# Transformer block: normalised cross-attention, masked softmax attention, routed expert layers

A Trainium2 kernel in raw Bass, and a series of changes to it. Each change is traced through the code, then its result is given.

The cross-attention loop walks 8 batches of 1601 context rows in six parts, which gives `PER` = 13 chunks of up to 128 rows per batch and 104 chunks in all. For each chunk PE forms scores in PSUM, and DVE and AC turn them into weights in one of two `tt` slots: 1 + s for positive s and 1/(1 + |s|) otherwise. DVE splits `tt` into `sh` and `sl_` for the value matmuls of `pv`, Pool sums `tt` into `dacc`, and `tail` sums `dacc` over partitions and divides by it. Each engine has one semaphore; `mark` returns the count an instruction will bring it to, and the lists `t_free`, `sd_free`, `s_free`, `sc_free`, `vv_free` and others carry those counts to the next user of a slot. A second attention and the expert layers follow.

## The inputs

The reference program's inputs, by name, type and shape:

~~~text
x: float32 [8, 64, 512]
ctx_1024: float32 [8, 1601, 512]
L0_xattn_Wq: float32 [512, 512]
L0_xattn_bq: float32 [512]
L0_xattn_Wk: float32 [512, 512]
L0_xattn_bk: float32 [512]
L0_xattn_Wv: float32 [512, 512]
L0_xattn_bv: float32 [512]
L0_xattn_Wo: float32 [512, 512]
L0_xattn_bo: float32 [512]
L0_attn_Wk: float32 [512, 64]
L0_attn_Wv: float32 [512, 64]
L0_attn_Wq: float32 [8, 512, 64]
L0_attn_Wp: float32 [512, 512]
L0_attn_bp: float32 [512]
L0_ffn_rW: float32 [512, 8]
L0_ffn_rb: float32 [8]
L0_ffn_W1: float32 [8, 512, 2048]
L0_ffn_b1: float32 [8, 2048]
L0_ffn_W2: float32 [8, 2048, 512]
L0_ffn_b2: float32 [8, 512]
L0_ffn_sW1: float32 [2, 512, 2048]
L0_ffn_sb1: float32 [2, 2048]
L0_ffn_sW2: float32 [2, 2048, 512]
L0_ffn_sb2: float32 [2, 512]
~~~

## The kernel

This version passes the check below. Parts that the changes do not touch are left out, as marked.

~~~python
from contextlib import ExitStack
import concourse.bass as bass
from concourse import mybir
F32 = mybir.dt.float32
F32R = mybir.dt.float32r
BF16 = mybir.dt.bfloat16
U32 = mybir.dt.uint32
I32 = mybir.dt.int32
ALU = mybir.AluOpType
ACT = mybir.ActivationFunctionType
AX = mybir.AxisListType
P = 128
D = 512
NB = 8
NQ = 64
SKV = 1601
PARTS = [(0, 256), (256, 256), (512, 256), (768, 256), (1024, 256), (1280, 321)]
NPT = len(PARTS)
WID = 322
EPS = 1e-5
XSCALE = float(32) ** -0.5
ASCALE = float(512) ** -0.5
NE = 8
HID = 2048
class Engine:
    def __init__(self, name, sem):
        self.name, self.sem, self.n, self.ops, self.seen = name, sem, 0, [], {}
    def wait(self, *marks):
        for m in marks:
            if m is None:
                continue
            sem, value = m
            if self.seen.get(id(sem), 0) >= value:
                continue
            self.seen[id(sem)] = value
            self.ops.append(lambda e, sem=sem, value=value: e.wait_ge(sem, value))
    def do(self, fn):
        self.ops.append(fn)
    def mark(self, fn):
        self.n += 1
        sem = self.sem
        self.ops.append(lambda e: fn(e).then_inc(sem, 1))
        return (sem, self.n)
    def when(self, cond):
        self.outer = self.ops
        self.ops = []
        self.outer.append((cond, self.ops))
    def always(self):
        self.ops = self.outer
    def emit(self, e, ops=None):
        for op in self.ops if ops is None else ops:
            if isinstance(op, tuple):
                with e.If(op[0]()):
                    self.emit(e, op[1])
            else:
                op(e)
class Landing:
    def __init__(self, sem):
        self.sem, self.n = sem, 0
    def load(self, q, dst, src):
        self.n += 16
        sem = self.sem
        q.do(lambda e: e.dma_start(dst, src).then_inc(sem, 16))
        return (sem, self.n)
def build(nc, x, ctx0, ctx1, ctx2, ctx3, ctx4, ctx5, wq, bq, wk, bk, wv, bv, wo, bo, ak, av, aq, ap_, abp, rw, rb,
          w1, b1, w2, b2, out):
    ctxs = [ctx0, ctx1, ctx2, ctx3, ctx4, ctx5]
    st = ExitStack()
    with st:
        def sb(name, shape, dt=F32):
            return st.enter_context(nc.sbuf_tensor(name, shape, dt))
        def sem(name):
            return st.enter_context(nc.semaphore(name))
        PE, DVE, AC, PL, SP = (Engine(n, sem("done_" + n)) for n in ("pe", "dve", "act", "pool", "sp"))
        def landing(name):
            return Landing(sem("load_" + name))
        bank = [st.enter_context(nc.psum_tensor(f"bank{i}", [P, 512], F32)) for i in range(8)]
        sc2 = None
        NR = 9
# ... lines 80 to 108 left out
        def sb1(name, shape, dt=F32):
            return part1.enter_context(nc.sbuf_tensor(name, shape, dt))
# ... lines 111 to 125 left out
        qbl = sb1("qbl", [P, 2, 4, 256], F32R)
        tt = sb1("tt", [P, 2, 1024])
        sh = sb1("sh", [P, 2, 1024], F32R)
        sl_ = sb1("sl", [P, 2, 1024], F32R)
        sel = sb1("sel", [P, 4, P])
        wkt = tt[:, :, :].rearrange("p a (c n) -> p (a c) n", c=2)
        wvt = qc
        dacc = xn[:, :, :].rearrange("p (a c) n -> p a (c n)", a=2)
        cU = xT[:, 0, :].rearrange("p (a g q) -> p a g q", a=2, g=4)
        rden = xT[:, 1, 0:256]
# ... lines 136 to 142 left out
        def load_ctx(i):
            b, s = divmod(i, NPT)
            n = PARTS[s][1]
            ctx_loaded[i] = c_ctx[i % 2].load(SP, ctxt[:, i % 2, 0:4 * n], ctxs[s][b])
        load_ctx(0)
# ... lines 148 to 195 left out
        def layernorm(src, srcs_ready, ident_ready, banks, bank_free, between=None):
# ... lines 197 to 202 left out
            AC.wait(m, m_eps)
            m = AC.mark(lambda e: e.activation(sd[:], mv[:, :, 1], ACT.Sqrt, bias=epsb[:, 0:1]))
            DVE.wait(m)
            m = DVE.mark(lambda e: e.reciprocal(rstd[:], sd[:]))
            DVE.wait(m)
            ms = []
            for t in range(4):
                ms.append(DVE.mark(lambda e, t=t: e.tensor_scalar(xn[:, t, :], src[:, t, :], mv[:, t, 0:1],
                                                                  rstd[:, t:t + 1], ALU.subtract, ALU.mult)))
            if between is not None:
                between()
            PE.wait(ident_ready)
            done = []
            for c in range(4):
# ... lines 217 to 225 left out
                E = (AC, DVE)[c % 2]
                E.wait(m)
                if E is AC:
                    done.append(E.mark(lambda e, c=c: e.copy(xT[:, c, :], banks[c][:])))
                else:
                    done.append(E.mark(lambda e, c=c: e.tensor_copy(xT[:, c, :], banks[c][:])))
            return done, ms
        def split(hi, lo, src, ready, E_lo):
            AC.wait(*ready)
            mh = AC.mark(lambda e: e.copy(hi, src))
            E_lo.wait(*ready, mh)
            ml_ = E_lo.mark(lambda e: e.tensor_tensor(lo, src, hi.bitcast(F32), ALU.subtract))
            return mh, ml_
        _, m_wks = split(wkh[:], wkl[:], wkt, [m_wk], DVE)
        cx_ready = {}
        cx_free = [None, None]
        def split_ctx(i):
            s, u = i % NPT, i % 2
            n = PARTS[s][1]
            src = ctxt[:, u, 0:4 * n].rearrange("p (c k) -> p c k", c=4)
            mh, ml_ = split(cxh[:, u, :, 0:n], cxl[:, u, :, 0:n], src,
                            [ctx_loaded[i], cx_free[u], m_pad], PL)
            cx_ready[i] = (mh, ml_)
            if i + 2 < NPT * NB:
                SP.wait(ml_)
                load_ctx(i + 2)
        pj = [bank[0], bank[1]]
        pj_free = [None, None]
        pj_n = [0]
        scb = [(bank[2], bank[3]), (bank[4], bank[5])]
        po = (bank[6], bank[7])
        kT_free = [None, None]
        vv_free = [None, None]
        k_ready, v_ready = {}, {}
        t_free = [None, None]
        sd_free = [None, None]
        dacc_m = [None]
        s_free = [None, None]
        def take_pj():
            i = pj_n[0] % 2
            pj_n[0] += 1
            return i
        def proj_steps(i):
            b, s = divmod(i, NPT)
            n = PARTS[s][1]
            u = i % 2
            nn_ = n + n % 2
            three = lambda h, l: ((h, 0), (h, 1), (l, 0))
            steps = []
            def kstep(g):
                def run():
                    j = take_pj()
                    PE.wait(pj_free[j], m_wks, *cx_ready[i])
                    for c in range(4):
                        for x_, (w_, lo_) in enumerate(three(wkh, wkl)):
                            mv_ = (cxh, cxl)[lo_]
                            f = lambda e, c=c, w_=w_, mv_=mv_, x_=x_: e.matmul(
                                pj[j][:, 0:nn_], w_[:, c, g * P:(g + 1) * P], mv_[:, u, c, 0:nn_],
                                start=(c == 0 and x_ == 0), stop=(c == 3 and x_ == 2))
                            m = PE.mark(f) if (c == 3 and x_ == 2) else PE.do(f)
                    AC.wait(m, kT_free[u], m_sm)
                    mh = AC.mark(lambda e: e.activation(kh[:, u, g, 0:n], pj[j][:, 0:n], ACT.Identity,
                                                        bias=bkt[:, g:g + 1]))
                    DVE.wait(mh, kT_free[u])
                    k_ready[i, g] = pj_free[j] = DVE.mark(lambda e: e.scalar_tensor_tensor(
                        kl[:, u, g, 0:n], pj[j][:, 0:n], bkt[:, g:g + 1], kh[:, u, g, 0:n].bitcast(F32),
                        ALU.add, ALU.subtract))
                return run
            def vstep(k):
                kn = min(P, n - k * P)
                def run():
                    j = take_pj()
                    PE.wait(pj_free[j], m_wvs, *cx_ready[i])
                    for c in range(4):
                        for x_, (w_, lo_) in enumerate(three(cxh, cxl)):
                            mv_ = (wvh, wvl)[lo_]
                            f = lambda e, c=c, w_=w_, mv_=mv_, x_=x_: e.matmul(
                                pj[j][0:kn, :], w_[:, u, c, k * P:k * P + kn], mv_[:, c, :],
                                start=(c == 0 and x_ == 0), stop=(c == 3 and x_ == 2))
                            m = PE.mark(f) if (c == 3 and x_ == 2) else PE.do(f)
                    if k == (n + P - 1) // P - 1:
                        cx_free[u] = m
                    AC.wait(m, vv_free[u])
                    mh = AC.mark(lambda e: e.copy(vh[0:kn, u, k, :], pj[j][0:kn, :]))
                    DVE.wait(mh, vv_free[u])
                    v_ready[i, k] = pj_free[j] = DVE.mark(lambda e: e.tensor_tensor(
                        vl[0:kn, u, k, :], pj[j][0:kn, :], vh[0:kn, u, k, :].bitcast(F32), ALU.subtract))
                return run
            return [kstep(g) for g in range(4)] + [vstep(k) for k in range((n + P - 1) // P)]
        chunks = [(b * NPT + s, k, min(P, PARTS[s][1] - k * P)) for b in range(NB) for s in range(NPT)
                  for k in range((PARTS[s][1] + P - 1) // P)]
        PER = len(chunks) // NB
        s_ready = {}
        qb_ready = {}
        qb_free = [None, None]
        def batch_queries(b):
            y = b % 2
            for h in range(4):
                r = slice(32 * h, 32 * h + 32)
                AC.wait(*q_done, m_q0, qb_free[y])
                mh = AC.mark(lambda e, h=h, r=r: e.copy(qbh[r, y, :, 64 * h:64 * h + 64],
                                                        qc[r, :, 64 * b:64 * b + 64]))
                DVE.wait(mh, qb_free[y], m_q0)
                m = DVE.mark(lambda e, h=h, r=r: e.tensor_tensor(
                    qbl[r, y, :, 64 * h:64 * h + 64], qc[r, :, 64 * b:64 * b + 64],
                    qbh[r, y, :, 64 * h:64 * h + 64].bitcast(F32), ALU.subtract))
            qb_ready[b] = (mh, m)
        def scores(n):
            i, k, kn = chunks[n]
            u, w, b = i % 2, n % 2, i // NPT
            lo, hi = scb[w]
            PE.wait(*sc_free[w], *qb_ready[b])
            for g in range(4):
                PE.wait(k_ready[i, g])
                tgt = (lo, hi)[g // 2][0:kn, 256 * (g % 2):256 * (g % 2) + 256]
                for x_, (k_, q_) in enumerate(((kh, qbh), (kh, qbl), (kl, qbh))):
                    f = lambda e, g=g, tgt=tgt, k_=k_, q_=q_, x_=x_: e.matmul(
                        tgt, k_[:, u, g, k * P:k * P + kn], q_[:, b % 2, g, :], start=(x_ == 0), stop=(x_ == 2))
                    m = PE.mark(f) if (g % 2 and x_ == 2) else PE.do(f)
                if g % 2:
                    hb = g // 2
                    r = slice(512 * hb, 512 * hb + 512)
                    pb_ = (lo, hi)[hb]
                    DVE.wait(m, t_free[w], sd_free[w])
                    mt = DVE.mark(lambda e, r=r, pb_=pb_: e.tensor_scalar(tt[0:kn, w, r], pb_[0:kn, :], -1.0, 0.0,
                                                                         ALU.mult, ALU.max))
            if n % PER == PER - 1:
                qb_free[b % 2] = m
            if k == (PARTS[i % NPT][1] + P - 1) // P - 1:
                kT_free[u] = m
            AC.wait(mt)
            ml = AC.mark(lambda e: e.activation(tt[0:kn, w, :], tt[0:kn, w, :], ACT.Ln, bias=1.0))
            AC.wait(ml)
            me = AC.mark(lambda e: e.activation(tt[0:kn, w, :], tt[0:kn, w, :], ACT.Exp, scale=-1.0))
            return n, me
        def finish(n, me):
            i, k, kn = chunks[n]
            w = n % 2
            DVE.wait(me)
            for hb in range(2):
                r = slice(512 * hb, 512 * hb + 512)
                pb_ = scb[w][hb]
                mm = DVE.mark(lambda e, r=r, pb_=pb_: e.scalar_tensor_tensor(
                    tt[0:kn, w, r], pb_[0:kn, :], 0.0, tt[0:kn, w, r], ALU.max, ALU.add))
                sc_free[w][hb] = mm
            DVE.wait(mm, s_free[w])
            mh = DVE.mark(lambda e: e.tensor_copy(sh[0:kn, w, :], tt[0:kn, w, :]))
            DVE.wait(mh)
            t_free[w] = s_ready[n] = DVE.mark(lambda e: e.tensor_tensor(
                sl_[0:kn, w, :], tt[0:kn, w, :], sh[0:kn, w, :].bitcast(F32), ALU.subtract))
        def pv(n):
            i, k, kn = chunks[n]
            u, w = i % 2, n % 2
            first, last = n % PER == 0, n % PER == PER - 1
            PE.wait(s_ready[n], v_ready[i, k])
            if first:
                PE.wait(*po_free)
            for g in range(4):
                for x_, (v_, s_) in enumerate(((vh, sh), (vh, sl_), (vl, sh))):
                    f = lambda e, g=g, v_=v_, s_=s_, x_=x_: e.matmul(
                        po[g // 2][:, 256 * (g % 2):256 * (g % 2) + 256],
                        v_[0:kn, u, k, g * P:(g + 1) * P], s_[0:kn, w, 256 * g:256 * g + 256],
                        start=(first and g % 2 == 0 and x_ == 0), stop=(last and g % 2 == 1 and x_ == 2),
                        skip_group_check=True)
                    m = PE.mark(f) if (g == 3 and x_ == 2) else PE.do(f)
            s_free[w] = m
            y = (n // PER) % 2
            PL.wait(s_ready[n], dacc_m[0])
            if first:
                PL.wait(dacc_free[y])
                dacc_m[0] = PL.mark(lambda e: e.tensor_copy(dacc[0:kn, y, :], tt[0:kn, w, :]))
            else:
                dacc_m[0] = PL.mark(lambda e: e.tensor_tensor(dacc[0:kn, y, :], dacc[0:kn, y, :], tt[0:kn, w, :],
                                                              ALU.add))
            sd_free[w] = dacc_m[0]
            if k == (PARTS[i % NPT][1] + P - 1) // P - 1:
                vv_free[u] = m
            return m
        x2_ready = [None] * 4
        def batch_out(b, m):
            y = b % 2
            md = dacc_m[0]
            for hb, E in ((0, DVE), (1, AC)):
                E.wait(m, cU_free[y])
                src = po[hb][:, :].rearrange("p (g h q) -> p g h q", g=2, h=4)
                for h in range(4):
                    r = slice(32 * h, 32 * h + 32)
                    cp = (lambda e, o, i_: e.copy(o, i_)) if E is AC else (lambda e, o, i_: e.tensor_copy(o, i_))
                    f = lambda e, cp=cp, r=r, h=h, src=src, hb=hb: cp(e, cU[r, y, 2 * hb:2 * hb + 2, :],
                                                                      src[r, :, h, :])
                    mm = E.mark(f)
                po_free[hb] = mm
            def tail():
                j = take_pj()
                PE.wait(pj_free[j], md, m_sel)
                dv = dacc[:, y, :].rearrange("p (g h q) -> p g h q", g=4, h=4)
                for h in range(4):
                    f = lambda e, h=h: e.matmul(pj[j][:, 0:256], sel[:, h, :], dv[:, :, h, :],
                                                start=(h == 0), stop=(h == 3))
                    m = PE.mark(f) if h == 3 else PE.do(f)
                dacc_free[y] = m
                DVE.wait(m, cT_free[0] if y == 0 else None)
                pj_free[j] = m = DVE.mark(lambda e: e.reciprocal(rden, pj[j][:, 0:256]))
                DVE.wait(m, *po_free_of)
                m = DVE.mark(lambda e: e.tensor_tensor(cU[:, y, :, :], cU[:, y, :, :],
                                                       rden.rearrange("p (g q) -> p g q", g=4), ALU.mult))
                DVE.wait(m, m_sm)
                m = DVE.mark(lambda e: e.tensor_tensor(cT[:, :, 64 * y:64 * y + 64], cU[:, y, :, :], bvt[:],
                                                       ALU.add))
                cU_free[y] = m
                return m
            def tail2(m):
                if b % 2:
                    t = b // 2
                    i2 = take_pj()
                    PE.wait(pj_free[i2], m, m_wo)
                    for kk in range(4):
                        f = lambda e, kk=kk: e.matmul(pj[i2][:], cT[:, kk, :], wot[:, kk, :],
                                                      start=(kk == 0), stop=(kk == 3))
                        mo = PE.mark(f) if kk == 3 else PE.do(f)
                    cT_free[0] = mo
                    DVE.wait(mo, m_xr)
                    x2_ready[t] = pj_free[i2] = DVE.mark(lambda e: e.tensor_tensor(
                        xres[:, t, :], pj[i2][:], xres[:, t, :], ALU.add))
            po_free_of = list(po_free)
            tail = (tail, tail2)
            return tail
        split_ctx(0)
        first_steps = proj_steps(0)
        m_wvs = None
        def first_keys():
            nonlocal m_wvs
            for _ in range(4):
                first_steps.pop(0)()
            _, m_wvs = split(wvh[:], wvl[:], wvt[:], [m_wv], DVE)
        ln1, _ = layernorm(xres, [m_x] * 4, m_id, bank[2:6], [None] * 4, first_keys)
# ... lines 462 to 465 left out
        m_bqs = DVE.mark(lambda e: e.tensor_scalar(bqs[:], bqt[:], XSCALE, None, ALU.mult))
        AC.wait(m_bqs, m_wvs)
        AC.do(lambda e: e.preload_act_table_set("natural_log_exp_and_others"))
        PE.wait(m_wq)
        q_done = []
        for g in range(4):
            bk_ = bank[(6, 7, 2, 3)[g]]
            if g > 1:
                PE.wait(ln1[g - 2])
            for c in range(4):
                PE.wait(ln1[c])
                f = lambda e, g=g, c=c, bk_=bk_: e.matmul(bk_[:], wqt[:, c, g * P:(g + 1) * P], xT[:, c, :],
                                                          start=(c == 0), stop=(c == 3))
                m = PE.mark(f) if c == 3 else PE.do(f)
            AC.wait(m)
            q_done.append(AC.mark(lambda e, g=g, bk_=bk_: e.activation(qc[:, g, :], bk_[:], ACT.Identity,
                                                                      bias=bqs[:, g:g + 1], scale=XSCALE)))
        m_xT1 = m
        SP.wait(m)
        m_wo = c_wo.load(SP, wot[:], wo)
        for t in range(4):
            m_xr = DVE.mark(lambda e, t=t: e.tensor_tensor(xres[:, t, :], xres[:, t, :], bot[:], ALU.add))
        batch_queries(0)
        po_free = [q_done[0], q_done[1]]
        sc_free = [[q_done[2], q_done[3]], [ln1[2], ln1[3]]]
        dacc_free = [m_xT1, m_xT1]
        cU_free = [m_xT1, m_xT1]
        cT_free = [m_xT1]
        nparts = NPT * NB
        tail = mt_ = None
        prev = None
        nn = 0
        for i in range(nparts):
            steps = proj_steps(i + 1) if i + 1 < nparts else []
            nk = (PARTS[i % NPT][1] + P - 1) // P
            for k in range(nk):
                take = (len(steps) + nk - k - 1) // (nk - k)
                now = scores(nn)
                if k == 1 and i + 2 < nparts:
                    split_ctx(i + 2)
                if nn % PER == 8 and i // NPT + 1 < NB:
                    batch_queries(i // NPT + 1)
                if prev is not None:
                    finish(*prev)
                for _ in range(take):
                    steps.pop(0)()
                if tail is not None and nn % PER == 2:
                    mt_ = tail[0]()
                if tail is not None and nn % PER == 4:
                    tail[1](mt_)
                    tail = None
                if prev is not None:
                    m = pv(prev[0])
                    if prev[0] % PER == PER - 1:
                        tail = batch_out(chunks[prev[0]][0] // NPT, m)
                prev = now
                nn += 1
        finish(*prev)
        m = pv(prev[0])
        tail = batch_out(NB - 1, m)
        tail[1](tail[0]())
        part1.close()
        NBLK = 15
        regs = {}
        p1_end = x2_ready[3]
        ln2, _ = layernorm(xres, x2_ready, m_id, bank[2:6], [sc_free[0][0], sc_free[0][1], sc_free[1][0], sc_free[1][1]])
        ring = sb("ring", [P, NR, 2048])
        ring_land = [landing(f"ring{i}") for i in range(NR)]
        ring_free = {}
        units = [("s", e, q, kind) for e in (8, 9) for q in range(4) for kind in (0, 1)]
        units += [("r", k, q, kind) for k in range(NBLK) for kind in (0, 1) for q in range(4)]
        number = {u: n for n, u in enumerate(units)}
        loaded = {}
        def load_unit(u):
            n = number[u]
            what, k, q, kind = u
            SP.wait(ring_free[units[n - NR]] if n >= NR else p1_end)
            src = (w1, w2)[kind]
            land = ring_land[n % NR]
            if what == "s":
                loaded[u] = land.load(SP, ring[:, n % NR, :], src[k, q])
            else:
                land.n += 16
                SP.do(lambda e: e.dma_start(ring[:, n % NR, :], src[regs["e", k], q]).then_inc(land.sem, 16))
                loaded[u] = (land.sem, land.n)
        part2 = ExitStack()
        def sb2(name, shape, dt=F32):
            return part2.enter_context(nc.sbuf_tensor(name, shape, dt))
        aqt = sb2("aqt", [P, 4, D])
        apt = sb2("apt", [P, 4, D])
        K2 = sb2("K2", [64, D])[:]
# ... lines 557 to 580 left out
        for h in range(8):
# ... lines 582 to 587 left out
            E = (AC, DVE)[h % 2]
            E.wait(m)
            dst = Q2v[:, :, h, :]
            src = bank[bi][0:64, :].rearrange("p (b t) -> p b t", b=8)
            if E is AC:
                mq2[h] = bfree[bi] = E.mark(lambda e, dst=dst, src=src: e.copy(dst, src))
            else:
# ... lines 595 to 622 left out
        for bp in range(4):
# ... lines 624 to 627 left out
            m = bfree[2 + bp] = DVE.mark(lambda e, sl=sl, ps=ps: e.scalar_tensor_tensor(
                sl, ps, ASCALE, mask[:].unsqueeze(1).to_broadcast([P, 8, 64]), ALU.mult, ALU.add))
            DVE.wait(m)
            m = DVE.mark(lambda e, sl=sl, a8=a8: e.tensor_reduce(mx[:, a8], sl, AX.X, ALU.max))
# ... lines 632 to 634 left out
            AC.wait(m)
            mp_.append(AC.mark(lambda e, sl=sl: e.activation(sl, sl, ACT.Exp)))
        mn_ = []
        for bp in range(4):
            sl = sm[:, 512 * bp:512 * bp + 512].rearrange("p (a s) -> p a s", s=64)
            a8 = slice(8 * bp, 8 * bp + 8)
            DVE.wait(mp_[bp])
            m = DVE.mark(lambda e, sl=sl, a8=a8: e.tensor_reduce(rs[:, a8], sl, AX.X, ALU.add))
            DVE.wait(m)
            m = DVE.mark(lambda e, a8=a8: e.reciprocal(rs[:, a8], rs[:, a8]))
# ... lines 645 to 663 left out
        for b in range(8):
# ... lines 665 to 669 left out
            E = (DVE, AC)[b % 2]
            E.wait(m)
            pv4 = bank[bi][:].rearrange("p (h x t) -> p h x t", h=4, x=2)
            for h2 in range(2):
                q = slice(64 * h2, 64 * h2 + 64)
                dst, src = oTv[q, :, 64 * b:64 * b + 64], pv4[q, :, h2, :]
                if E is AC:
                    m = E.mark(lambda e, dst=dst, src=src: e.copy(dst, src))
                else:
# ... lines 679 to 682 left out
        for t in range(4):
            m = DVE.mark(lambda e, t=t: e.tensor_tensor(xres[:, t, :], xres[:, t, :], bpt[:], ALU.add))
        DVE.wait(m)
        for t in range(4):
# ... lines 687 to 692 left out
            DVE.wait(m)
            m = DVE.mark(lambda e, t=t, bi=bi: e.tensor_tensor(xres[:, t, :], bank[bi][:], xres[:, t, :], ALU.add))
            bfree[bi] = m
            x3_ready.append(m)
# ... lines 697 to 700 left out
        G = sb("G", [P, 2, 4, P])
        GA = xT[:, 0, :].rearrange("p (t k) -> p t k", t=4)
        GB = xT[:, 1, :].rearrange("p (t k) -> p t k", t=4)
# ... lines 704 to 727 left out
        def sb3(name, shape, dt=F32):
            return part3.enter_context(nc.sbuf_tensor(name, shape, dt))
# ... lines 730 to 737 left out
        def split_unit(n):
            if n >= 16:
                return
            u = units[n]
            x_ = n % 3
            ready = [loaded[u], p2_end] + ([ws_free[n - 3]] if n >= 3 else [])
            mh, ml_ = split(wsh[:, x_, :], wsl[:, x_, :], ring[:, n % NR, :], ready, DVE)
            ws_ready[n] = (mh, ml_)
            ring_free[u] = ml_
            if units[n + NR][0] == "s":
                load_unit(units[n + NR])
# ... lines 749 to 765 left out
        def dve(fn, *waits):
            DVE.wait(chain[0], *waits)
            chain[0] = DVE.mark(fn)
            return chain[0]
        chain = [None]
        def route1():
            b_free2 = dve(lambda e: e.tensor_tensor(gates[:], bank[2][:, 0:32].rearrange("p (t e) -> p t e", t=4),
                                                    rbt[:].unsqueeze(1).to_broadcast([P, 4, 8]), ALU.add), m_gates)
            for t in range(4):
                dve(lambda e, t=t: e.max(top[:, t, :], gates[:, t, :]))
# ... lines 776 to 778 left out
            AC.wait(m)
            me = AC.mark(lambda e: e.activation(pr[:, :, 1], pr[:, :, 0], ACT.Exp))
            dve(lambda e: e.tensor_copy(tif[:], tidx[:]))
            for n_ in range(2):
                dve(lambda e, n_=n_: e.tensor_tensor(oh[:, n_, :, :], iota8[:].unsqueeze(1).to_broadcast([P, 4, 8]),
                                                     tif[:, :, n_:n_ + 1].to_broadcast([P, 4, 8]), ALU.is_equal))
            m_sel8 = dve(lambda e: e.tensor_tensor(sel8[:], oh[:, 0, :, :], oh[:, 1, :, :], ALU.add))
            dve(lambda e: e.tensor_scalar(pr[:, :, 2], pr[:, :, 1], 1.0, None, ALU.add), me)
            dve(lambda e: e.reciprocal(pr[:, :, 2], pr[:, :, 2]))
            dve(lambda e: e.tensor_tensor(pr[:, :, 3], pr[:, :, 2], pr[:, :, 1], ALU.mult))
# ... lines 789 to 791 left out
            dve(lambda e: e.memset(wts[:], 0.5))
            m_w = dve(lambda e: e.tensor_tensor(wts[:, :, 0:8], ohw[:, 0, :, :], ohw[:, 1, :, :], ALU.add))
            PE.wait(m_sel8, b_free2, m_io)
            for t in range(4):
# ... lines 796 to 799 left out
            for t_ in range(4):
                f = lambda e, t_=t_: e.matmul(bank[2][:, 32:40], ones[:], sel8[:, t_, :], start=(t_ == 0),
                                              stop=(t_ == 3))
                m_pos = PE.mark(f) if t_ == 3 else PE.do(f)
            return m_pos, m_w
        def route2(m_pos, m_w):
            PE.wait(m_w, ln3[3])
# ... lines 807 to 813 left out
            for n_ in range(3):
                dve(lambda e, n_=n_: e.scalar_tensor_tensor(nbk[:, (n_ + 1) % 2, :], cnt[:], 128.0 * (n_ + 1),
                                                            nbk[:, n_ % 2, :], ALU.is_gt, ALU.add))
            src = nbk[:, 1, :]
            for n_, d in enumerate((1, 2, 4)):
                dve(lambda e, n_=n_, d=d, src=src: e.tensor_copy(ends[:, n_, 0:d], src[:, 0:d]))
                dve(lambda e, n_=n_, d=d, src=src: e.tensor_tensor(ends[:, n_, d:8], src[:, d:8], src[:, 0:8 - d],
                                                                   ALU.add))
                src = ends[:, n_, :]
            end = ends[:, 2, :]
            dve(lambda e: e.tensor_tensor(kcmp[:], kio[:], end.unsqueeze(1).to_broadcast([P, 15, 8]), ALU.is_ge))
            dve(lambda e: e.tensor_reduce(kexp[:, 0:15], kcmp[:], AX.X, ALU.add))
            dve(lambda e: e.tensor_scalar(kexp[:, 0:15], kexp[:, 0:15], 7.0, None, ALU.min))
            dve(lambda e: e.tensor_copy(kexp[:, 15:16], end[:, 7:8]))
            m_int = dve(lambda e: e.tensor_copy(kint[:], kexp[:]))
            dve(lambda e: e.tensor_tensor(base[:], end, nbk[:, 1, :], ALU.subtract))
            m_b2 = dve(lambda e: e.scalar_tensor_tensor(gsl[:], base[:].unsqueeze(1).to_broadcast([P, 4, 8]), 128.0,
                                                        bank[2][:, 0:32].rearrange("p (t e) -> p t e", t=4),
                                                        ALU.mult, ALU.add))
            dve(lambda e: e.tensor_tensor(gse[:], oh[:], gsl[:].unsqueeze(1).to_broadcast([P, 2, 4, 8]), ALU.mult))
            dve(lambda e: e.tensor_reduce(gs[:], gse[:], AX.X, ALU.add))
            for E in (SP, PE, AC, DVE):
                E.wait(m_int)
                E.do(lambda e, E=E: regs.__setitem__(("n", E.name), e.value_load(kint[0:1, 15:16], min_val=0,
                                                                               max_val=NBLK)))
            return m_wT, m_b2
        bank3_free = [None]
        G_free = [None, None]
# ... lines 842 to 844 left out
        def build_G(k):
            y = k % 2
            dve(lambda e: e.tensor_scalar(gsk[:, y, :, :], gs[:], -128.0 * k, None, ALU.add))
            io = iota128[:].unsqueeze(1).to_broadcast([P, 4, P])
            for n_, X in ((0, GA), (1, GB)):
                dve(lambda e, n_=n_, X=X: e.tensor_tensor(X, io, gsk[:, y, n_, :].unsqueeze(2).to_broadcast(
                    [P, 4, P]), ALU.is_equal), gw_used[0])
            mg = dve(lambda e: e.tensor_tensor(G[:, y, :, :], GA, GB, ALU.add), G_free[y])
            for n_, X in ((0, GA), (1, GB)):
                dve(lambda e, n_=n_, X=X: e.tensor_tensor(X, X, pr[:, :, 2 + n_:3 + n_].to_broadcast(
                    [P, 4, P]), ALU.mult))
            mw = dve(lambda e: e.tensor_tensor(GA, GA, GB, ALU.add))
            g_marks[k] = (mg, mw)
        gw_used = [m_gates]
        def gather(k):
# ... lines 860 to 862 left out
            for c in range(4):
                for t in range(4):
                    f = lambda e, c=c, t=t: e.matmul(bank[3][:, P * c:P * c + P], xn[:, t, P * c:P * c + P],
                                                     G[:, y, t, :], start=(t == 0), stop=(t == 3))
                    m = PE.mark(f) if (c == 3 and t == 3) else PE.do(f)
            G_free[y] = m
            DVE.wait(m, xg_free[y])
            xg_ready[k] = bank3_free[0] = DVE.mark(lambda e: e.tensor_copy(
                xg[:, y, :, :], bank[3][:].rearrange("p (c k) -> p c k", c=4)))
        def turn(k):
            y = k % 2
            PE.wait(g_marks[k][1], bank3_free[0])
            for t in range(4):
                f = lambda e, t=t: e.transpose(bank[3][:, P * t:P * t + P], GA[:, t, :], ident[:])
                m = PE.mark(f) if t == 3 else PE.do(f)
            gw_used[0] = m
            AC.wait(m, gwt_free[y])
            gwt_ready[k] = bank3_free[0] = AC.mark(lambda e: e.copy(
                GwT[:, y, :, :], bank[3][:].rearrange("p (c k) -> p c k", c=4)))
        def load_block(k):
            if k >= NE:
                SP.when(lambda k=k: regs["n", "sp"] > k)
            SP.do(lambda e: regs.__setitem__(("e", k), e.value_load(kint[0:1, k:k + 1], min_val=0, max_val=7)))
            m = b1_land[k]
            SP.do(lambda e: e.dma_start(b1r[:, k, :], b1[regs["e", k]]).then_inc(m.sem, 16))
            for kind in (0, 1):
                for q in range(4):
                    load_unit(("r", k, q, kind))
            if k >= NE:
                SP.always()
# ... lines 893 to 896 left out
        def hid(n):
# ... lines 898 to 913 left out
            hfree[b_] = mg = AC.mark(lambda e: e.activation(hr[:, n % 2, :], bank[b_][:], ACT.Gelu,
                                                            bias=b1s[:, e_, j:j + 1]))
            DVE.wait(mg, hb_free.get(n - 4))
            mh = DVE.mark(lambda e: e.tensor_copy(hh[:, r_, :], hr[:, n % 2, :]))
            DVE.wait(mh)
            h_done[n] = DVE.mark(lambda e: e.tensor_tensor(hl[:, r_, :], hr[:, n % 2, :], hh[:, r_, :].bitcast(F32),
                                                           ALU.subtract))
            return un if jj == 3 else None
        def down(n):
            e_, j = order[n]
# ... lines 924 to 929 left out
            for t in range(4):
                for k_, (h_, w_) in enumerate(((hh, wsh), (hh, wsl), (hl, wsh))):
                    f = lambda e, t=t, k_=k_, h_=h_, w_=w_: e.matmul(
                        bank[4 + t][:], h_[:, r_, P * t:P * t + P], w_[:, un % 3, 512 * jj:512 * jj + 512],
                        start=(n == 0 and k_ == 0), stop=(n == 31 and k_ == 2))
                    m = PE.mark(f) if k_ == 2 else PE.do(f)
                if n == 31:
# ... lines 937 to 945 left out
        LAG = 3
# ... lines 947 to 1048 left out
        for t in range(4):
            DVE.do(lambda e, t=t: e.tensor_tensor(xres[:, t, :], bank[4 + t][:], xres[:, t, :],
                                                  ALU.add).then_inc(s_fin, 1))
        c_out = landing("out")
        for t in range(4):
# ... lines 1054 to 1062 left out
def kernel(**inputs):
# ... lines 1064 to 1068 left out
    def rows(w):
        return c(w.reshape(4, P, -1).transpose(1, 0, 2))
    def spread(v):
        return c(np.broadcast_to(v.reshape(1, -1), (P, v.size)))
# ... lines 1073 to 1099 left out
    args = {k: nc.dram_tensor("in_" + k, v.shape, mybir.dt.from_np(v.dtype), kind="ExternalInput").ap()
            for k, v in arrays.items()}
    o = nc.dram_tensor("out_0", (4, P, D), F32, kind="ExternalOutput").ap()
# ... lines 1103 to 1106 left out
~~~

## The check

Each version is built for the chip and then run in the instruction-level simulator with its race detector on. The run must end, and the outputs must be finite and agree with the reference within bounds. A version can fail by a data race (a PSUM bank conflict among them), a semaphore race, a deadlock, NaN or inf, wrong values, a read of memory that it has not written, or a refusal by the build. The simulator fills memory that was never written with NaN and refuses most reads of bytes that still belong to an earlier tile.

## Change 1, to the kernel above

~~~diff
--- before.py
+++ after.py
@@ -260,6 +260,7 @@
         t_free = [None, None]
         sd_free = [None, None]
         dacc_m = [None]
+        dacc_of = {}
         s_free = [None, None]
         def take_pj():
             i = pj_n[0] % 2
@@ -368,7 +369,20 @@
                 mm = DVE.mark(lambda e, r=r, pb_=pb_: e.scalar_tensor_tensor(
                     tt[0:kn, w, r], pb_[0:kn, :], 0.0, tt[0:kn, w, r], ALU.max, ALU.add))
                 sc_free[w][hb] = mm
-            DVE.wait(mm, s_free[w])
+            b, y, first = i // NPT, (i // NPT) % 2, n % PER == 0
+            PL.wait(mm, dacc_m[0])
+            if first:
+                PL.wait(dacc_free[y])
+                dacc_m[0] = PL.mark(lambda e: e.tensor_copy(dacc[0:kn, y, :], tt[0:kn, w, :]))
+            else:
+                dacc_m[0] = PL.mark(lambda e: e.tensor_tensor(dacc[0:kn, y, :], dacc[0:kn, y, :], tt[0:kn, w, :],
+                                                              ALU.add))
+            sd_free[w] = dacc_m[0]
+            dacc_of[b] = dacc_m[0]
+        def finish2(n):
+            i, k, kn = chunks[n]
+            w = n % 2
+            DVE.wait(s_free[w])
             mh = DVE.mark(lambda e: e.tensor_copy(sh[0:kn, w, :], tt[0:kn, w, :]))
             DVE.wait(mh)
             t_free[w] = s_ready[n] = DVE.mark(lambda e: e.tensor_tensor(
@@ -389,22 +403,13 @@
                         skip_group_check=True)
                     m = PE.mark(f) if (g == 3 and x_ == 2) else PE.do(f)
             s_free[w] = m
-            y = (n // PER) % 2
-            PL.wait(s_ready[n], dacc_m[0])
-            if first:
-                PL.wait(dacc_free[y])
-                dacc_m[0] = PL.mark(lambda e: e.tensor_copy(dacc[0:kn, y, :], tt[0:kn, w, :]))
-            else:
-                dacc_m[0] = PL.mark(lambda e: e.tensor_tensor(dacc[0:kn, y, :], dacc[0:kn, y, :], tt[0:kn, w, :],
-                                                              ALU.add))
-            sd_free[w] = dacc_m[0]
             if k == (PARTS[i % NPT][1] + P - 1) // P - 1:
                 vv_free[u] = m
             return m
         x2_ready = [None] * 4
         def batch_out(b, m):
             y = b % 2
-            md = dacc_m[0]
+            md = dacc_of[b]
             for hb, E in ((0, DVE), (1, AC)):
                 E.wait(m, cU_free[y])
                 src = po[hb][:, :].rearrange("p (g h q) -> p g h q", g=2, h=4)
@@ -493,37 +498,43 @@
         cT_free = [m_xT1]
         nparts = NPT * NB
         tail = mt_ = None
-        prev = None
-        nn = 0
-        for i in range(nparts):
-            steps = proj_steps(i + 1) if i + 1 < nparts else []
+        late = None
+        steps = []
+        nchunks = len(chunks)
+        for n in range(nchunks + 2):
+            i, k, _ = chunks[n] if n < nchunks else (nparts - 1, 2, 0)
             nk = (PARTS[i % NPT][1] + P - 1) // P
-            for k in range(nk):
+            if n < nchunks:
+                if k == 0:
+                    steps = proj_steps(i + 1) if i + 1 < nparts else []
                 take = (len(steps) + nk - k - 1) // (nk - k)
-                now = scores(nn)
+                now = scores(n)
                 if k == 1 and i + 2 < nparts:
                     split_ctx(i + 2)
-                if nn % PER == 8 and i // NPT + 1 < NB:
+                if n % PER == 8 and i // NPT + 1 < NB:
                     batch_queries(i // NPT + 1)
-                if prev is not None:
-                    finish(*prev)
-                for _ in range(take):
-                    steps.pop(0)()
-                if tail is not None and nn % PER == 2:
-                    mt_ = tail[0]()
-                if tail is not None and nn % PER == 4:
-                    tail[1](mt_)
-                    tail = None
-                if prev is not None:
-                    m = pv(prev[0])
-                    if prev[0] % PER == PER - 1:
-                        tail = batch_out(chunks[prev[0]][0] // NPT, m)
-                prev = now
-                nn += 1
-        finish(*prev)
-        m = pv(prev[0])
-        tail = batch_out(NB - 1, m)
-        tail[1](tail[0]())
+            else:
+                take, now = 0, None
+            if n >= 2:
+                m = pv(n - 2)
+                if (n - 2) % PER == PER - 1:
+                    tail = batch_out(chunks[n - 2][0] // NPT, m)
+            if take:
+                steps.pop(0)()
+            if late is not None:
+                finish(*late)
+            if take > 1:
+                steps.pop(0)()
+            if late is not None:
+                finish2(late[0])
+            for _ in range(take - 2):
+                steps.pop(0)()
+            if tail is not None and (n % PER == 3 or n >= nchunks):
+                mt_ = tail[0]()
+            if tail is not None and (n % PER == 5 or n >= nchunks):
+                tail[1](mt_)
+                tail = None
+            late = now
         part1.close()
         NBLK = 15
         regs = {}
~~~

The change moves the Pool accumulation into `dacc` from `pv` to `finish`, splits the `sh`/`sl_` work into `finish2`, records marks in `dacc_of`, and runs `pv` two chunks behind `scores`. Two things are to be checked: whether `vh` and `vl` are rewritten only after the later `pv` has read them, and whether `finish2` reads `tt` only after the `scalar_tensor_tensor` writes of `finish` have landed.

`vstep` writes `vh` after `AC.wait(m, vv_free[u])` and `vl` after `DVE.wait(mh, vv_free[u])`. During part `i` it refills the slot of part `i - 1`, whose last `pv` is emitted at `k == 1`, ahead of that trip's steps. At `k == 0` `take` is at most 4 and the first four steps are `kstep`s, so every `vstep` finds that mark set. `vh` and `vl` are safe.

In trip `n` = 1, `finish(0)` issues two `scalar_tensor_tensor` writes of `tt[0:kn, 0, r]` on DVE. Up to `finish2(0)` only Pool waits for them, in `PL.wait(mm, dacc_m[0])`. `finish2(0)` has `DVE.wait(s_free[w])`, but `pv(0)` first runs in trip 2, so `s_free[0]` is `None` and `wait` skips it. The `vstep` in between makes DVE wait for an AC mark, and the newest DVE mark AC has waited for is `mt` of `scores(1)`, issued before `finish(0)`.

So `tensor_copy` into `sh` reads `tt` with no semaphore behind those writes. The Trainium skill's VectorE page says the pipeline drain is not a visibility fence, and that AWS's compiler treats a same-engine read after write as needing a semaphore. This is a race on `tt`.

Verdict: it fails with a data race.

Result: the version failed with a data race.

~~~text
RaceCondition: Single-core race (core 0)
READ(tt) without proper synchronization with prior op WRITE(tt) which is DVE instruction #49, but this READ is only synchronized with DVE instructions through #47.
Prior Instruction I-9757 : DVE TensorScalarPtr out=[dt.float32@tt_set:[[2048, 128], [1, 512]]] in=[dt.float32@bank2_set:[[512, 128], [1, 512]], 0, dt.float32@tt_set:[[2048, 128], [1, 512]]] op0=AluOpType.max reverse0=False op1=AluOpType.add reverse1=False apply_transpose=False is_tensor_scalar_addr=False is_scalar_tensor_tensor=True is_tensor_tensor_scan=False negate_second_output=False  update:S[done_dve]++1
Current Instruction I-9761 : DVE TensorCopy out=[dt.float32r@sh_set:[[2048, 128], [1, 1024]]] in=[dt.float32@tt_set:[[2048, 128], [1, 1024]]]  update:S[done_dve]++1
~~~

## Change 2, to the kernel above

~~~diff
--- before.py
+++ after.py
@@ -260,6 +260,7 @@
         t_free = [None, None]
         sd_free = [None, None]
         dacc_m = [None]
+        dacc_of = {}
         s_free = [None, None]
         def take_pj():
             i = pj_n[0] % 2
@@ -368,7 +369,20 @@
                 mm = DVE.mark(lambda e, r=r, pb_=pb_: e.scalar_tensor_tensor(
                     tt[0:kn, w, r], pb_[0:kn, :], 0.0, tt[0:kn, w, r], ALU.max, ALU.add))
                 sc_free[w][hb] = mm
-            DVE.wait(mm, s_free[w])
+            b, y, first = i // NPT, (i // NPT) % 2, n % PER == 0
+            PL.wait(mm, dacc_m[0])
+            if first:
+                PL.wait(dacc_free[y])
+                dacc_m[0] = PL.mark(lambda e: e.tensor_copy(dacc[0:kn, y, :], tt[0:kn, w, :]))
+            else:
+                dacc_m[0] = PL.mark(lambda e: e.tensor_tensor(dacc[0:kn, y, :], dacc[0:kn, y, :], tt[0:kn, w, :],
+                                                              ALU.add))
+            sd_free[w] = dacc_m[0]
+            dacc_of[b] = dacc_m[0]
+        def finish2(n):
+            i, k, kn = chunks[n]
+            w = n % 2
+            DVE.wait(s_free[w], sc_free[w][1])
             mh = DVE.mark(lambda e: e.tensor_copy(sh[0:kn, w, :], tt[0:kn, w, :]))
             DVE.wait(mh)
             t_free[w] = s_ready[n] = DVE.mark(lambda e: e.tensor_tensor(
@@ -404,7 +418,7 @@
         x2_ready = [None] * 4
         def batch_out(b, m):
             y = b % 2
-            md = dacc_m[0]
+            md = dacc_of[b]
             for hb, E in ((0, DVE), (1, AC)):
                 E.wait(m, cU_free[y])
                 src = po[hb][:, :].rearrange("p (g h q) -> p g h q", g=2, h=4)
@@ -493,37 +507,43 @@
         cT_free = [m_xT1]
         nparts = NPT * NB
         tail = mt_ = None
-        prev = None
-        nn = 0
-        for i in range(nparts):
-            steps = proj_steps(i + 1) if i + 1 < nparts else []
+        late = None
+        steps = []
+        nchunks = len(chunks)
+        for n in range(nchunks + 2):
+            i, k, _ = chunks[n] if n < nchunks else (nparts - 1, 2, 0)
             nk = (PARTS[i % NPT][1] + P - 1) // P
-            for k in range(nk):
+            if n < nchunks:
+                if k == 0:
+                    steps = proj_steps(i + 1) if i + 1 < nparts else []
                 take = (len(steps) + nk - k - 1) // (nk - k)
-                now = scores(nn)
+                now = scores(n)
                 if k == 1 and i + 2 < nparts:
                     split_ctx(i + 2)
-                if nn % PER == 8 and i // NPT + 1 < NB:
+                if n % PER == 8 and i // NPT + 1 < NB:
                     batch_queries(i // NPT + 1)
-                if prev is not None:
-                    finish(*prev)
-                for _ in range(take):
-                    steps.pop(0)()
-                if tail is not None and nn % PER == 2:
-                    mt_ = tail[0]()
-                if tail is not None and nn % PER == 4:
-                    tail[1](mt_)
-                    tail = None
-                if prev is not None:
-                    m = pv(prev[0])
-                    if prev[0] % PER == PER - 1:
-                        tail = batch_out(chunks[prev[0]][0] // NPT, m)
-                prev = now
-                nn += 1
-        finish(*prev)
-        m = pv(prev[0])
-        tail = batch_out(NB - 1, m)
-        tail[1](tail[0]())
+            else:
+                take, now = 0, None
+            if n >= 2:
+                m = pv(n - 2)
+                if (n - 2) % PER == PER - 1:
+                    tail = batch_out(chunks[n - 2][0] // NPT, m)
+            if take:
+                steps.pop(0)()
+            if late is not None:
+                finish(*late)
+            if take > 1:
+                steps.pop(0)()
+            if late is not None:
+                finish2(late[0])
+            for _ in range(take - 2):
+                steps.pop(0)()
+            if tail is not None and (n % PER == 3 or n >= nchunks):
+                mt_ = tail[0]()
+            if tail is not None and (n % PER == 5 or n >= nchunks):
+                tail[1](mt_)
+                tail = None
+            late = now
         part1.close()
         NBLK = 15
         regs = {}
~~~

The change adds a Pool accumulation into `dacc` to `finish`, moves the `sh`/`sl_` split into `finish2`, takes `md` from `dacc_of`, and runs `pv` two chunks behind `scores`. Two things are to be checked: whether each chunk enters `dacc` exactly once per batch, and whether `tt[0:kn, w, :]` still holds chunk `n` at every Pool read issued for it.

`finish` copies or adds `tt` into `dacc`, and `pv` still holds its own `PL.wait(s_ready[n], dacc_m[0])` with the same copy or add. Of a batch's 13 chunks, the first is copied twice, the second copy replacing the first. The other 12 are issued as two additions each, so `dacc` would hold a wrong sum.

Chunk 0 lives in `tt` slot 0. Trip `n` = 1 emits `finish(0)`, whose Pool copy sets `sd_free[0]`, and `finish2(0)`, which sets `t_free[0]`. Trip 2 begins with `scores(2)`, also slot 0: its `tensor_scalar` waits for `t_free[0]` and that `sd_free[0]`, then overwrites `tt`. Only afterwards does trip 2 emit `pv(0)`, whose Pool copy reads `tt[0:kn, 0, :]`. That copy waits for `s_ready[0]`, the very mark in `t_free[0]`, and for the earlier Pool copy.

DVE's write therefore waits for the Pool copy of `finish` and not for that of `pv`, and the two run unordered on the same bytes. The race arises at chunk 2, long before the doubled sum could reach an output comparison.

Verdict: it fails with a data race.

Result: the version failed with a data race.

~~~text
RaceCondition: Single-core race (core 0)
WRITE(tt) without proper synchronization with prior op READ(tt) which is Pool instruction #27, but this WRITE is only synchronized with Pool instructions through #26.
Prior Instruction I-14349 :  PL TensorCopy wait:S[done_pool]>=21 out=[dt.float32@xn_set:[[2048, 128], [1, 1024]]] in=[dt.float32@tt_set:[[2048, 128], [1, 1024]]]  update:S[done_pool]++1
Current Instruction I-9770 : DVE TensorScalarPtr wait:S[done_pool]>=21 out=[dt.float32@tt_set:[[2048, 128], [1, 512]]] in=[dt.float32@bank2_set:[[512, 128], [1, 512]], -1, 0] op0=AluOpType.mult reverse0=False op1=AluOpType.max reverse1=False apply_transpose=False is_tensor_scalar_addr=False is_scalar_tensor_tensor=False is_tensor_tensor_scan=False negate_second_output=False  update:S[done_dve]++1
~~~

## Change 3, to the kernel above

~~~diff
--- before.py
+++ after.py
@@ -260,6 +260,7 @@
         t_free = [None, None]
         sd_free = [None, None]
         dacc_m = [None]
+        dacc_of = {}
         s_free = [None, None]
         def take_pj():
             i = pj_n[0] % 2
@@ -368,7 +369,20 @@
                 mm = DVE.mark(lambda e, r=r, pb_=pb_: e.scalar_tensor_tensor(
                     tt[0:kn, w, r], pb_[0:kn, :], 0.0, tt[0:kn, w, r], ALU.max, ALU.add))
                 sc_free[w][hb] = mm
-            DVE.wait(mm, s_free[w])
+            b, y, first = i // NPT, (i // NPT) % 2, n % PER == 0
+            PL.wait(mm, dacc_m[0])
+            if first:
+                PL.wait(dacc_free[y])
+                dacc_m[0] = PL.mark(lambda e: e.tensor_copy(dacc[0:kn, y, :], tt[0:kn, w, :]))
+            else:
+                dacc_m[0] = PL.mark(lambda e: e.tensor_tensor(dacc[0:kn, y, :], dacc[0:kn, y, :], tt[0:kn, w, :],
+                                                              ALU.add))
+            sd_free[w] = dacc_m[0]
+            dacc_of[b] = dacc_m[0]
+        def finish2(n):
+            i, k, kn = chunks[n]
+            w = n % 2
+            DVE.wait(s_free[w], sc_free[w][1])
             mh = DVE.mark(lambda e: e.tensor_copy(sh[0:kn, w, :], tt[0:kn, w, :]))
             DVE.wait(mh)
             t_free[w] = s_ready[n] = DVE.mark(lambda e: e.tensor_tensor(
@@ -389,15 +403,6 @@
                         skip_group_check=True)
                     m = PE.mark(f) if (g == 3 and x_ == 2) else PE.do(f)
             s_free[w] = m
-            y = (n // PER) % 2
-            PL.wait(s_ready[n], dacc_m[0])
-            if first:
-                PL.wait(dacc_free[y])
-                dacc_m[0] = PL.mark(lambda e: e.tensor_copy(dacc[0:kn, y, :], tt[0:kn, w, :]))
-            else:
-                dacc_m[0] = PL.mark(lambda e: e.tensor_tensor(dacc[0:kn, y, :], dacc[0:kn, y, :], tt[0:kn, w, :],
-                                                              ALU.add))
-            sd_free[w] = dacc_m[0]
             if k == (PARTS[i % NPT][1] + P - 1) // P - 1:
                 vv_free[u] = m
             return m
@@ -493,37 +498,43 @@
         cT_free = [m_xT1]
         nparts = NPT * NB
         tail = mt_ = None
-        prev = None
-        nn = 0
-        for i in range(nparts):
-            steps = proj_steps(i + 1) if i + 1 < nparts else []
+        late = None
+        steps = []
+        nchunks = len(chunks)
+        for n in range(nchunks + 2):
+            i, k, _ = chunks[n] if n < nchunks else (nparts - 1, 2, 0)
             nk = (PARTS[i % NPT][1] + P - 1) // P
-            for k in range(nk):
+            if n < nchunks:
+                if k == 0:
+                    steps = proj_steps(i + 1) if i + 1 < nparts else []
                 take = (len(steps) + nk - k - 1) // (nk - k)
-                now = scores(nn)
+                now = scores(n)
                 if k == 1 and i + 2 < nparts:
                     split_ctx(i + 2)
-                if nn % PER == 8 and i // NPT + 1 < NB:
+                if n % PER == 8 and i // NPT + 1 < NB:
                     batch_queries(i // NPT + 1)
-                if prev is not None:
-                    finish(*prev)
-                for _ in range(take):
-                    steps.pop(0)()
-                if tail is not None and nn % PER == 2:
-                    mt_ = tail[0]()
-                if tail is not None and nn % PER == 4:
-                    tail[1](mt_)
-                    tail = None
-                if prev is not None:
-                    m = pv(prev[0])
-                    if prev[0] % PER == PER - 1:
-                        tail = batch_out(chunks[prev[0]][0] // NPT, m)
-                prev = now
-                nn += 1
-        finish(*prev)
-        m = pv(prev[0])
-        tail = batch_out(NB - 1, m)
-        tail[1](tail[0]())
+            else:
+                take, now = 0, None
+            if n >= 2:
+                m = pv(n - 2)
+                if (n - 2) % PER == PER - 1:
+                    tail = batch_out(chunks[n - 2][0] // NPT, m)
+            if take:
+                steps.pop(0)()
+            if late is not None:
+                finish(*late)
+            if take > 1:
+                steps.pop(0)()
+            if late is not None:
+                finish2(late[0])
+            for _ in range(take - 2):
+                steps.pop(0)()
+            if tail is not None and (n % PER == 3 or n >= nchunks):
+                mt_ = tail[0]()
+            if tail is not None and (n % PER == 5 or n >= nchunks):
+                tail[1](mt_)
+                tail = None
+            late = now
         part1.close()
         NBLK = 15
         regs = {}
~~~

The change moves the Pool accumulation into `dacc` from `pv` to `finish`, puts the `sh`/`sl_` split in `finish2` behind `s_free[w]` and `sc_free[w][1]`, and runs `pv` two chunks behind `scores`. Two things are to be checked: whether `dacc_m[0]`, when `batch_out` reads it, marks that batch's last accumulation, and whether `sc_free[w][1]` orders `finish2` after both writes of its chunk's `tt`.

`batch_out(b, m)` is called in trip `n` = 13b + 14, right after `pv(13b + 12)` and ahead of that trip's `finish`. The trip before emitted `finish(13b + 12)`, the batch's last chunk, and `finish` alone now updates `dacc_m[0]`. So `md = dacc_m[0]` is the batch's last accumulation; `finish(13b + 13)`, the next batch's first, follows later in the trip. At the end, trip 104 emits `finish(103)`, and trip 105, with `late` as `None`, emits `pv(103)` and `batch_out(7)`.

`finish(n)` stores the marks of its two `scalar_tensor_tensor` writes in `sc_free[w][0]` and `sc_free[w][1]`. Between it and `finish2(n)` at most one projection step runs, and that touches neither `tt` nor `sc_free`. `sc_free[w][1]` is the higher DVE count, and VectorE's queue is strict FIFO, so waiting for it covers both halves.

`scores(n + 2)` reuses the slot one trip later. It waits for `t_free[w]` from `finish2(n)` and `sd_free[w]` from the Pool read in `finish(n)`, both already set. Every reader of `tt` is covered.

Verdict: it passes the check.

Result: the version passed the check.

## Change 4, to the kernel above

~~~diff
--- before.py
+++ after.py
@@ -389,15 +389,6 @@
                         skip_group_check=True)
                     m = PE.mark(f) if (g == 3 and x_ == 2) else PE.do(f)
             s_free[w] = m
-            y = (n // PER) % 2
-            PL.wait(s_ready[n], dacc_m[0])
-            if first:
-                PL.wait(dacc_free[y])
-                dacc_m[0] = PL.mark(lambda e: e.tensor_copy(dacc[0:kn, y, :], tt[0:kn, w, :]))
-            else:
-                dacc_m[0] = PL.mark(lambda e: e.tensor_tensor(dacc[0:kn, y, :], dacc[0:kn, y, :], tt[0:kn, w, :],
-                                                              ALU.add))
-            sd_free[w] = dacc_m[0]
             if k == (PARTS[i % NPT][1] + P - 1) // P - 1:
                 vv_free[u] = m
             return m
~~~

The change deletes from `pv` the Pool instructions that copy or add `tt` into `dacc`, with their waits and the updates of `dacc_m` and `sd_free`. Two things are to be checked: whether `dacc[:, y, :]` holds the batch's sum of `tt` when the `sel` matmuls of `tail` read it, and whether `t_free[w]` and `sd_free[w]` keep `scores` from overwriting `tt` before its last reader.

`dacc` is a view of `xn`: `xn[:, :, :].rearrange("p (a c) n -> p a (c n)", a=2)`. The removed Pool instructions were the only ones that put `tt` into it. What it holds during the loop is what the first `layernorm` wrote with `tensor_scalar(xn[:, t, :], ...)`, the normalised rows of `xres`. `dacc_m[0]` stays `None`, so `md` is `None`, `wait` skips it, and the `sel` matmuls of `tail` run on those rows. `e.reciprocal(rden, pj[j][:, 0:256])` then inverts sums of mean-free values of either sign, which come near zero, where sums of positive weights belong.

`sd_free` stays `[None, None]`, but Pool no longer reads `tt`. The readers left are the AC activations, the additions of `finish`, and the two DVE instructions that fill `sh` and `sl_`. `t_free[w]` is the mark of the last of these, and `scores` waits for it before its `tensor_scalar`, so `tt` is not overwritten early.

Nothing races and the bytes of `xn` have been written, so the run reaches the end. `cU` is multiplied by unrelated and partly enormous reciprocals, and the attention output is wrong.

Verdict: it gives wrong values.

Result: the version gave wrong values.

~~~text
output 0 (8, 64, 512): relative error 8.969e+03 (under 2e-2 is asked for); farthest at (0, 30, 374): 411560.28125 for -0.7793906331062317
~~~
